# Four transformer layers with self-attention, context attention and gated MLP blocks

A Trainium2 kernel in raw Bass, and a series of changes to it. Each change is traced through the code, then its result is given.

The kernel runs a list of sections (`Norm`, `Small`, `Big`, `Cross`, `Mlp`), and every engine walks that list in its own instruction stream. The tensor engine fills numbered work items in two PSUM buffers, `work[0]` and `work[1]`; `work_full` counts filled items, and `work_free[slot]` counts items released by the scalar or vector engine. Scores go through `st`, exponentials are taken on the scalar engine, weighted values collect in `oacc`, and in `Big` the gpsimd engine adds the exponentials into `psum` for the denominators. `Small` handles four quads of heads inside numbered units, while `Big` and `Cross` handle eight pairs, with the next pair prepared during the current one. Semaphore waits order the engines, and their values come from item, unit and step numbers that the engines compute from the same section objects.

## The inputs

The reference program's inputs, by name, type and shape:

~~~text
x: float32 [2, 512, 128]
ctx_768: float32 [2, 77, 96]
mask_BxS_bf0: bool [2, 512]
mask_BxS2_bf0: bool [2, 77]
L0_xattn_ln1_w: float32 [128]
L0_xattn_ln1_b: float32 [128]
L0_xattn_qkv_w: float32 [128, 384]
L0_xattn_qkv_b: float32 [384]
L0_xattn_proj_w: float32 [128, 128]
L0_xattn_proj_b: float32 [128]
L0_xattn_ln2_w: float32 [128]
L0_xattn_ln2_b: float32 [128]
L0_xattn_q_w: float32 [128, 128]
L0_xattn_q_b: float32 [128]
L0_xattn_k_w: float32 [96, 128]
L0_xattn_k_b: float32 [128]
L0_xattn_v_w: float32 [96, 128]
L0_xattn_v_b: float32 [128]
L0_xattn_out_w: float32 [128, 128]
L0_xattn_out_b: float32 [128]
L0_xattn_ln3_w: float32 [128]
L0_xattn_ln3_b: float32 [128]
L0_xattn_mlp1_w: float32 [128, 512]
L0_xattn_mlp1_b: float32 [512]
L0_xattn_mlp2_w: float32 [512, 128]
L0_xattn_mlp2_b: float32 [128]
L1_xattn_Wq: float32 [128, 128]
L1_xattn_bq: float32 [128]
L1_xattn_Wk: float32 [96, 128]
L1_xattn_bk: float32 [128]
L1_xattn_Wv: float32 [96, 128]
L1_xattn_bv: float32 [128]
L1_xattn_Wo: float32 [128, 128]
L1_xattn_bo: float32 [128]
L1_xattn_ln_g: float32 [128]
L1_xattn_ln_b: float32 [128]
L1_xattn_W1: float32 [128, 512]
L1_xattn_b1: float32 [512]
L1_xattn_W2: float32 [512, 128]
L1_xattn_b2: float32 [128]
L2_xattn_ln1_g: float32 [128]
L2_xattn_ln1_b: float32 [128]
L2_xattn_ln2_g: float32 [128]
L2_xattn_ln2_b: float32 [128]
L2_xattn_ln3_g: float32 [128]
L2_xattn_ln3_b: float32 [128]
L2_xattn_sa_wq: float32 [128, 1024]
L2_xattn_sa_wk: float32 [128, 1024]
L2_xattn_sa_wv: float32 [128, 1024]
L2_xattn_sa_wo: float32 [1024, 128]
L2_xattn_sa_bo: float32 [128]
L2_xattn_ca_wq: float32 [128, 1024]
L2_xattn_ca_wk: float32 [96, 1024]
L2_xattn_ca_wv: float32 [96, 1024]
L2_xattn_ca_wo: float32 [1024, 128]
L2_xattn_ca_bo: float32 [128]
L2_xattn_ff_w1: float32 [128, 1024]
L2_xattn_ff_b1: float32 [1024]
L2_xattn_ff_w2: float32 [512, 128]
L2_xattn_ff_b2: float32 [128]
L3_xattn_ln1_g: float32 [128]
L3_xattn_ln1_b: float32 [128]
L3_xattn_ln2_g: float32 [128]
L3_xattn_ln2_b: float32 [128]
L3_xattn_ln3_g: float32 [128]
L3_xattn_ln3_b: float32 [128]
L3_xattn_a1_wq: float32 [128, 1024]
L3_xattn_a1_wk: float32 [128, 1024]
L3_xattn_a1_wv: float32 [128, 1024]
L3_xattn_a1_wo: float32 [1024, 128]
L3_xattn_a1_bo: float32 [128]
L3_xattn_a2_wq: float32 [128, 1024]
L3_xattn_a2_wk: float32 [96, 1024]
L3_xattn_a2_wv: float32 [96, 1024]
L3_xattn_a2_wo: float32 [1024, 128]
L3_xattn_a2_bo: float32 [128]
L3_xattn_ff_w1: float32 [128, 1024]
L3_xattn_ff_b1: float32 [1024]
L3_xattn_ff_w2: float32 [512, 128]
L3_xattn_ff_b2: float32 [128]
~~~

## The kernel

This version passes the check below. Parts that the changes do not touch are left out, as marked.

~~~python
from contextlib import ExitStack
import concourse.bass as bass
from concourse import mybir
F32 = mybir.dt.float32
F32R = mybir.dt.float32r
BF16 = mybir.dt.bfloat16
U8 = mybir.dt.uint8
ALU = mybir.AluOpType
ACT = mybir.ActivationFunctionType
AX = mybir.AxisListType
P = 128
B = 2
T = 512
D = 128
N = B * T
TILES = N // P
QT = T // P
S = 77
SP_ = 78
DC = 96
H = 16
HS = 8
HB = 64
F = 512
FT = F // P
QUADS = H // 4
PAIRS = H // 2
ROWS = 32
ROW_MAX = 24
ROW_MASK = 25
BIG = 1e30
EPS = 1e-5
LN_NAMES = ["l0n1", "l0n2", "l0n3", "l1n", "l2n1", "l2n2", "l2n3", "l3n1", "l3n2", "l3n3"]
COLS = {}
for _n in LN_NAMES:
    COLS[_n + "g"] = len(COLS)
    COLS[_n + "b"] = len(COLS)
_c = len(COLS)
for _n, _k in (("l0m", FT), ("l1m", FT), ("l2m", 2 * FT), ("l3m", 2 * FT),
               ("l0saq", QUADS), ("l0sak", QUADS), ("l0caq", QUADS), ("l0cak", QUADS),
               ("l1caq", QUADS), ("l1cak", QUADS), ("nselq", 1), ("nselk", 1)):
    COLS[_n] = _c
    _c += _k
NCOLS = _c
ROW_NAMES = ["l0sao", "l0cao", "l1cao", "l2sao", "l2cao", "l3sao", "l3cao",
             "l0b2", "l1b2", "l2b2", "l3b2", "l0sav", "l0cav", "l1cav"]
ROWV = {n: i for i, n in enumerate(ROW_NAMES)}
WTS = {}
_c = 0
LOADS = [("l0sa",), ("l0ca", "l0m"), ("l1ca", "l1m"), ("l2m",), ("l3m",)]
LOAD_AT = []
for _g in LOADS:
    LOAD_AT.append(_c)
    for _n in _g:
        if _n.endswith("a"):
            for _p, _k in (("q", QUADS * P), ("k", QUADS * P), ("v", D), ("o", D)):
                WTS[_n + _p] = _c
                _c += _k
        else:
# ... lines 60 to 62 left out
            _c += F
LOAD_AT.append(_c)
NWTS = _c
class Item:
    def __init__(self, c, n=None, per=0):
        a, m, self.i = n if n is not None else (0, 0, None)
        self.c, self.step = c + per * a, per * m
        assert self.step % 2 == 0
    def _value(self, c, step):
        return c if self.i is None else self.i * step + c
    @property
    def slot(self):
        return self.c % 2
    def full(self):
        return self._value(self.c + 1, self.step)
    def free(self):
        return self._value(self.c // 2 + 1, self.step // 2)
    def vacant(self):
        return self._value(self.c // 2, self.step // 2)
    def first(self):
        return self.i is None and self.c < 2
def count(c, n, per):
    a, m, i = n
    return c + per * a if i is None else i * (per * m) + (c + per * a)
class Small:
    def __init__(self, name, causal, ctx, masked, into, base):
        self.name, self.causal, self.ctx, self.masked, self.into = name, causal, ctx, masked, into
        self.kt = 1 if ctx else QT
        self.kw = S if ctx else P
        self.m_list = ([(b, tp, None) for b in range(B) for tp in range(2)] if ctx else
                       [(b, hp, qt) for b in range(B) for hp in range(2) for qt in range(QT)])
        self.units = [(b, kt, hp) for b in range(B) for kt in range(self.kt) for hp in range(2)]
        self.first = [("V", 0, 0), ("Q", 0, 0), ("K", 0, 0)] + [("M", 0, k) for k in range(len(self.m_list))] \
            + [("T", 0, 0), ("Q", 1, 0), ("K", 1, 0)]
        order = list(self.first)
        for n in range(QUADS):
            order += sum(self.with_units(n), [])
        order += [("N", QUADS - 1, 0), ("A", 0, 0), ("O", 0, 0)]
        self.items = {k: Item(base["item"] + i) for i, k in enumerate(order)}
        self.unit0, self.o0, self.qk0, self.mrow0 = base["unit"], base["o"], base["qk"], base["mrow"]
        base["item"] += len(order)
        base["unit"] += QUADS * len(self.units)
        base["o"] += QUADS * 2
        base["qk"] += QUADS * 2
        base["mrow"] += QUADS
    def with_units(self, n):
        sched = [[] for _ in self.units]
        if n:
            sched[1].append(("N", n - 1, 0))
        if n + 1 < QUADS:
            ms, last = len(self.m_list), 2 if self.ctx else 11
            for u in range(1, last + 1):
                sched[u] += [("M", n + 1, k) for k in range(ms * (u - 1) // last, ms * u // last)]
            sched[last + 1].append(("T", n + 1, 0))
        if n + 2 < QUADS:
            sched[min(last + 2, len(sched) - 1)].append(("Q", n + 2, 0))
            sched[min(last + 3, len(sched) - 1)].append(("K", n + 2, 0))
        return sched
class Big:
    ctx, kt, kw, g, ms = False, QT, P, B * QT, B * QT
    np = 3 + ms + 1
    PREP = [0, 2] + list(range(4, np + 2))
    FIN = [1, 3]
    T = np - 1
    ADDS = B * (QT - 1)
    def __init__(self, name, base):
        self.name = name
        self.item0, self.unit0, self.o0 = base["item"], base["unit"], base["o"]
        self.hi0, self.w0, self.free_from = base["hi"], base["w"], base["big_end"]
        self.turn = self.np + 2
        self.turns0 = self.item0 + 2 * self.np
        base["item"] = self.turns0 + self.turn * (PAIRS - 2) + 4
        base["big_end"] = base["item"] - 1
        self.add0 = base["add"]
        self.w0s = self.add0 // self.ADDS
        base["add"] += 0 if self.ctx else PAIRS * self.ADDS
        base["unit"] += PAIRS * self.g
        base["o"] += PAIRS * 2
        base["hi"] += PAIRS * (1 if self.ctx else 2)
        base["w"] += PAIRS
    def prep(self, n, k):
        if n in ((0, 0, None), (1, 0, None)):
            return Item(self.item0 + n[0] * self.np + k)
        return Item(self.turns0 - 2 * self.turn + self.PREP[k], n, self.turn)
    def fin(self, n, k):
        if n in ((PAIRS - 2, 0, None), (PAIRS - 1, 0, None)):
            return Item(self.turns0 + self.turn * (PAIRS - 2) + 2 * (n[0] - PAIRS + 2) + k)
        return Item(self.turns0 + self.FIN[k], n, self.turn)
    def loaded(self, n, per):
        a, m, i = n
        c = per * ((self.w0 + a) // 2 + 1)
        return c if i is None else i * (per * m // 2) + c
class Cross(Big):
    ctx, kt, kw, g, ms = True, 1, S, B, B
    np = 6
    PREP = [1, 2, 3, 4, 5, 7]
    FIN = [0, 6]
    T = 5
class Norm:
    def __init__(self, name, src, base, split=False):
        self.name, self.src, self.split = name, src, split
        self.item0 = base["item"]
        base["item"] += 2
class Mlp:
    def __init__(self, name, gated, base):
        self.name, self.gated = name, gated
        self.item0 = base["item"]
        self.per = 2 if gated else 1
        base["item"] += FT * self.per + 1
    def gate(self, f):
        return Item(self.item0 + f * self.per)
    def up(self, f):
        return Item(self.item0 + f * self.per + 1)
    def out(self):
        return Item(self.item0 + FT * self.per)
def plan():
    base = dict(item=0, unit=0, o=0, qk=0, mrow=0, hi=0, w=0, big_end=None, add=0)
    return [
        Norm("l0n1", "x", base), Small("l0sa", True, False, True, "x", base),
        Norm("l0n2", "x", base), Small("l0ca", False, True, True, "x", base),
# ... lines 183 to 192 left out
def pair_steps(eng, body):
    body((0, 0, None), 0, True, False)
    with eng.Fori(0, (PAIRS - 2) // 2) as i:
        body((1, 2, i), 1, False, False)
        body((2, 2, i), 0, False, False)
    body((PAIRS - 1, 0, None), (PAIRS - 1) % 2, False, True)
def shift(n, by):
    return (n[0] + by, n[1], n[2])
def program(nc, x_in, ctx_in, tmask_row, tmask_col, cmask_row, cmask_col, cols_in, rows_in, wts_in, big_in, out):
    sections = plan()
    with ExitStack() as ctx:
        def sb(name, shape, dt=F32):
            return ctx.enter_context(nc.sbuf_tensor(name, shape, dt))
        def sem(name):
            return ctx.enter_context(nc.semaphore(name))
# ... lines 208 to 212 left out
        cols = sb("cols", [P, NCOLS])
        rows = sb("rows", [P, len(ROW_NAMES), D])
        wts = sb("wts", [P, NWTS])
        ident = sb("ident", [P, P])
# ... lines 217 to 234 left out
        with nc.sbuf_tensor("vs", [P, TILES, H, ROWS], F32) as vs:
# ... lines 236 to 267 left out
        st = ctx.enter_context(nc.psum_tensor("st", [P, 2, 512], F32))
        oacc = ctx.enter_context(nc.psum_tensor("oacc", [P, 2, 512], F32))
        work = [ctx.enter_context(nc.psum_tensor(f"work{i}", [P, 2, 512], F32)) for i in range(2)]
# ... lines 271 to 298 left out
        MADE = 22
# ... lines 300 to 302 left out
        def _(sp):
# ... lines 304 to 315 left out
            def load_pairs(s):
                wq, wk, wv, wo = big_in[s.name]
                kr = DC if s.ctx else D
                def load(n, buf, before):
# ... lines 320 to 326 left out
                    if before is not None:
                        sp.wait_ge(work_full, s.fin(before, 1).full())
                    sp.dma_start(bigw[:, buf, 3, :], wo[bass.ds(at, P), :]).then_inc(wo_loaded[buf], 16)
                if s.free_from is not None:
                    sp.wait_ge(work_full, Item(s.free_from).full())
                load((0, 0, None), 0, None)
                load((1, 0, None), 1, None)
# ... lines 334 to 343 left out
            last = sections[-1].out()
            sp.wait_ge(work_free[last.slot], last.free())
            sp.dma_start(out.rearrange("(t p) d -> p t d", p=P), x_res[:]).then_inc(stored, 16)
            sp.wait_ge(stored, 16)
        @block.gpsimd
        def _(pool):
# ... lines 350 to 381 left out
            def add_up(s):
                def body(n, buf, first, last):
                    if not first:
                        pool.wait_ge(work_full, s.fin(shift(n, -1), 0).full())
                        pool.sem_inc(pool_gate, 1)
                    for b in range(B):
                        for kt in range(1, QT):
                            g, step = b * QT + kt, b * (QT - 1) + kt
                            pool.wait_ge(exp_done, count(s.unit0 + g + 1, n, s.g))
                            pool.sem_inc(pool_gate, 1)
                            total = psum[:, b, :].rearrange("p (h q) -> p h q", h=2)
                            one = big_probs[(g - 1) % 4] if kt == 1 else total
                            if kt > 1:
                                pool.wait_ge(added, count(s.add0 + step - 1, n, s.ADDS))
                                pool.sem_inc(pool_gate, 1)
                            pool.tensor_tensor(total, one, big_probs[g % 4], ALU.add).then_inc(added, 1)
# ... lines 398 to 402 left out
        def _(pe):
# ... lines 404 to 407 left out
            def taken(it):
                pe.wait_ge(work_free[it.slot], it.free())
# ... lines 410 to 452 left out
            def small(s):
                kr = DC if s.ctx else D
                wv = wts[0:kr, WTS[s.name + "v"]:WTS[s.name + "v"] + D]
                def prepare(item):
                    what, n, k = item
                    it, buf = s.items[item], n % 2
                    if what == "Q":
                        w = open_item(it)
                        mm = both_halves(w, wts[:, WTS[s.name + "q"] + n * P:WTS[s.name + "q"] + (n + 1) * P], hT)
                    elif what == "K":
                        w = open_item(it)
                        wk = wts[0:kr, WTS[s.name + "k"] + n * P:WTS[s.name + "k"] + (n + 1) * P]
                        if s.ctx:
                            mm = pe.matmul(w[:, 0, 0:B * SP_], wk, ctxT[:], start=True, stop=not s.masked)
                            if s.masked:
                                mm = pe.matmul(w[:, 0, 0:B * SP_], mask_sel[:], cmask[:], start=False, stop=True)
                        else:
                            mm = both_halves(w, wk, hT, lambda b: pe.matmul(
                                w[:, b, :], mask_sel[:], tmask[:, b * T:(b + 1) * T], start=False, stop=True))
                    elif what == "M":
                        if k == 0:
                            pe.wait_ge(qk_done, s.qk0 + 2 * n + 2)
                        w = open_item(it)
                        b, part, qt = s.m_list[k]
                        if s.ctx:
                            for i in range(2):
                                q0 = b * T + (2 * part + i) * P
                                mm = pe.matmul(w[:, i, 0:4 * SP_], qs[:, buf, q0:q0 + P],
                                               ks[buf][:, :, b * SP_:(b + 1) * SP_], start=True, stop=True)
                        else:
                            keys, q0 = (qt + 1) * P, b * T + qt * P
                            for hh in range(2):
                                pe.matmul(w[:, hh, 0:keys], qs[:, buf, q0:q0 + P],
                                          ks[buf][:, 2 * part + hh, b * T:b * T + keys], start=True, stop=False,
                                          skip_group_check=True)
                                mm = pe.matmul(w[:, hh, qt * P:keys], ident_bf[:], after_q[:], start=False, stop=True,
                                               skip_group_check=True)
                    elif what == "N":
                        w = open_item(it)
                        pe.wait_ge(o_taken, s.o0 + 2 * n + 2)
                        for t in range(TILES):
                            mm = pe.transpose(w[:, t // QT, (t % QT) * P:(t % QT + 1) * P], onT[:, t * P:(t + 1) * P],
                                              ident[:])
                    else:
                        for k in (1, 2):
                            taken(s.items["M", n, len(s.m_list) - k])
                        w = open_item(it)
                        for t in range(TILES):
                            mm = pe.transpose(w[0:4, t // QT, (t % QT) * P:(t % QT + 1) * P], mneg[:, t, 0:4], ident[:])
                    mm.then_inc(work_full, 1)
# ... lines 503 to 549 left out
                prepare(("N", QUADS - 1, 0))
                taken(s.items["N", QUADS - 1, 0])
                transpose_out(s.items["A", 0, 0])
                project_out(s.items["O", 0, 0], s.items["A", 0, 0], wts[:, WTS[s.name + "o"]:WTS[s.name + "o"] + D])
# ... lines 554 to 567 left out
            def weigh_self(s, n, buf, g):
                b, kt = divmod(g, s.kt)
                pe.wait_ge(exp_done, count(s.unit0 + g + 1, n, s.g))
                if kt == 0:
                    pe.wait_ge(o_taken, count(s.o0 + b - 1, n, 2))
                for h in range(2):
                    mm = pe.matmul(oacc[h * HB:(h + 1) * HB, b, :], vb[:, buf, b * QT + kt, h, 0:HB], big_probs[g % 4][:, h, :],
                                   start=(kt == 0), stop=(kt == s.kt - 1), skip_group_check=True, tile_position=(0, h * HB))
                if kt == s.kt - 1:
                    mm.then_inc(o_full, 1)
            def finish(s, n, buf, k):
                if k == 0 and not s.ctx:
                    pe.wait_ge(added, count(s.add0 + s.ADDS, n, s.ADDS))
                    w = open_item(s.fin(n, 0))
                    for b in range(B):
                        for h in range(2):
                            mm = pe.matmul(w[h * HB:(h + 1) * HB, b, :], ones[:], psum[:, b, h * T:(h + 1) * T],
                                           start=True, stop=True, skip_group_check=True, tile_position=(0, h * HB))
                    mm.then_inc(work_full, 1)
                elif k == 0:
                    pe.wait_ge(o_taken, count(s.o0 + 2, n, 2))
                    transpose_out(s.fin(n, 0))
                else:
                    pe.wait_ge(wo_loaded[buf], s.loaded(n, 16))
                    if not s.ctx:
                        pe.wait_ge(scaled, count(s.w0s + 1, n, 1))
                    project_out(s.fin(n, 1), s.fin(n, 0), bigw[:, buf, 3, :])
            def max_rows(s, n):
                taken(s.prep(n, s.T - 1))
# ... lines 597 to 601 left out
            def big(s):
                def prepare(n, buf, k):
                    wq, wk, wv = bigw[:, buf, 0, :], bigw[:, buf, 1, :], bigw[:, buf, 2, :]
                    it = s.prep(n, k)
                    if k == s.T:
                        max_rows(s, n)
                        return
                    if k == 0:
                        pe.wait_ge(wqkv_loaded[buf], s.loaded(n, 48))
                    if k == 2:
                        values(it, wv, False)
                        return
                    w = open_item(it)
                    if k < 2:
                        mm = both_halves(w, wq if k == 0 else wk, hT)
                    else:
                        if k == 3:
                            taken(s.prep(n, 1))
                            if s.prep(n, 0).slot != s.prep(n, 1).slot:
                                taken(s.prep(n, 0))
                        b, t = divmod(k - 3, QT)
                        q0 = b * T + t * P
                        for h in range(2):
                            mm = pe.matmul(w[:, h, :], q1[:, buf, h, q0:q0 + P],
                                           k1[:, buf, h, b * T:(b + 1) * T], start=True, stop=True)
                    mm.then_inc(work_full, 1)
                def scores(n, buf, g):
                    b, kt = divmod(g, s.kt)
                    if g == 0:
                        taken(s.prep(n, s.T))
                    pe.wait_ge(exp_done, count(s.unit0 + g, n, s.g))
                    kc = b * T + kt * P
                    for h in range(2):
                        pe.matmul(st[:, h, :], k1[:, buf, h, kc:kc + P], q1[:, buf, h, b * T:(b + 1) * T],
                                  start=True, stop=False)
                        mm = pe.matmul(st[:, h, :], k2[:, buf, h, kc:kc + P], q2[:, buf, h, b * T:(b + 1) * T],
                                       start=False, stop=True)
                    mm.then_inc(st_full, 1)
                def body(n, buf, first, last):
                    nxt, prev, other = shift(n, 1), shift(n, -1), 1 - buf
                    with_unit = [[0, "A"], [], [1], ["O"], [2, 3], [4, 5], [6, 7, 8], [9, 10]]
                    for g in range(s.g):
                        scores(n, buf, g)
                        if g and g < s.g - 1:
                            weigh_self(s, n, buf, g - 1)
                        for k in with_unit[g]:
                            if k in ("A", "O"):
                                if not first:
                                    finish(s, prev, other, "AO".index(k))
                            elif not last:
                                prepare(nxt, other, k)
                    weigh_self(s, n, buf, s.g - 2)
                    if not last:
                        prepare(nxt, other, s.T)
                    weigh_self(s, n, buf, s.g - 1)
                pe.wait_ge(big_ready, 5)
                for k in range(s.np):
                    prepare((0, 0, None), 0, k)
                pair_steps(pe, body)
                finish(s, (PAIRS - 1, 0, None), 1, 0)
                finish(s, (PAIRS - 1, 0, None), 1, 1)
            def cross(s):
                def prepare(n, buf, k):
                    it = s.prep(n, k)
                    if k == 0:
                        pe.wait_ge(wqkv_loaded[buf], s.loaded(n, 48))
                        w = open_item(it)
                        mm = pe.matmul(w[:, 0, 0:B * SP_], bigw[0:DC, buf, 1, :], ctxT[:], start=True, stop=True)
                    elif k == 1:
                        values(it, bigw[0:DC, buf, 2, :], True)
                        return
                    elif k == 2:
                        taken(s.prep(n, 0))
                        w = open_item(it)
                        mm = pe.matmul(w[:, 0, 0:2 * B * SP_], bigw[:, buf, 0, :], kz[:].rearrange("p h c -> p (h c)"),
                                       start=True, stop=True)
                    elif k < s.T:
                        b = k - 3
                        w = open_item(it)
                        if b == 0:
                            taken(s.prep(n, 2))
                        for t in range(QT):
                            q0 = b * T + t * P
                            mm = pe.matmul(w[:, t // 2, (t % 2) * 2 * SP_:(t % 2 + 1) * 2 * SP_], h_hi[:, q0:q0 + P],
                                           g_hi.rearrange("p (h b c) -> p b h c", h=2, b=B)[:, b], start=True, stop=True)
                    else:
                        max_rows(s, n)
                        return
                    mm.then_inc(work_full, 1)
                def scores(n, b):
                    if b == 0:
                        taken(s.prep(n, s.T))
                    pe.wait_ge(exp_done, count(s.unit0 + b, n, s.g))
                    q = slice(b * T, (b + 1) * T)
                    for h in range(2):
                        c = slice((h * B + b) * SP_, (h * B + b) * SP_ + S)
                        passes = [(g_hi[:, c], h_hi[:, q]), (g_hi[:, c], h_lo[:, q]), (g_lo[:, c], h_hi[:, q]),
                                  (sel[:, h, 0:S], mrow[:, q])]
                        for i, (keys, queries) in enumerate(passes):
                            mm = pe.matmul(st[0:S, h, :], keys, queries, start=(i == 0), stop=(i == len(passes) - 1))
                    mm.then_inc(st_full, 1)
                def body(n, buf, first, last):
                    nxt, prev, other = shift(n, 1), shift(n, -1), 1 - buf
                    scores(n, 0)
                    if not first:
                        finish(s, prev, other, 0)
                    if not last:
                        prepare(nxt, other, 0)
                    scores(n, 1)
                    if not last:
                        prepare(nxt, other, 1)
                        prepare(nxt, other, 2)
                    weigh(s, n, buf, 0)
                    if not last:
                        prepare(nxt, other, 3)
                        prepare(nxt, other, 4)
                    if not first:
                        finish(s, prev, other, 1)
                    if not last:
                        prepare(nxt, other, s.T)
                    weigh(s, n, buf, 1)
                for k in range(s.np):
                    prepare((0, 0, None), 0, k)
                pe.wait_ge(h_split, 1 if s.name == "l2ca" else 2)
                pair_steps(pe, body)
                finish(s, (PAIRS - 1, 0, None), 1, 0)
                finish(s, (PAIRS - 1, 0, None), 1, 1)
            def mlp(s):
                w1, w2 = WTS[s.name + "1"], WTS[s.name + "2"]
# ... lines 731 to 770 left out
        def _(act):
# ... lines 772 to 774 left out
            def norm(s):
# ... lines 776 to 778 left out
                for k in range(2):
                    it = Item(s.item0 + k)
                    w = filled(it)
                    dst = hT[:, k * T:(k + 1) * T]
                    if s.name:
                        g, b = COLS[s.name + "g"], COLS[s.name + "b"]
                        ins = act.activation(dst, w[:, 0, :], ACT.Identity, bias=cols[:, b:b + 1], scale=cols[:, g:g + 1])
                        if s.split:
                            ins = act.activation(h_hi[:, k * T:(k + 1) * T], w[:, 0, :], ACT.Identity,
                                                 bias=cols[:, b:b + 1], scale=cols[:, g:g + 1])
                    else:
                        ins = act.activation(dst, w[:, 0, :], ACT.Copy)
# ... lines 791 to 794 left out
            def small(s):
                def prepare(item):
                    what, n, _ = item
                    it = s.items[item]
                    if what in "QK":
                        k = "QK".index(what)
                        j = s.qk0 + 2 * n + k
                        w = filled(it)
                        if j >= 2:
                            act.wait_ge(qk_done, j - 1)
                        c = COLS[s.name + what.lower()] + n
                        if k == 1 and s.ctx:
                            dst, src = full[:, j % 2, 0:B * SP_], w[:, 0, 0:B * SP_]
                        else:
                            dst, src = full[:, j % 2, :], w[:, :, :]
                        act.activation(dst, src, ACT.Identity, bias=cols[:, c:c + 1])
                        rounded = half[:, j % 2, 0:dst.shape[-1]].bitcast(F32R)
                        act.activation(rounded, src, ACT.Identity, bias=cols[:, c:c + 1]).then_inc(work_free[it.slot], 1)
                    elif what == "T":
                        w = filled(it)
                        if n or s.mrow0:
                            act.wait_ge(mrow_done, 16 * (s.mrow0 + n))
                        act.activation(mT[:, :], w[0:4, :, :], ACT.Copy).then_inc(work_free[it.slot], 1)
                def take(n, b):
                    act.wait_ge(o_full, s.o0 + 2 * n + b + 1)
                    act.activation(onT[:, b * T:(b + 1) * T], oacc[:, b, :], ACT.Copy).then_inc(o_taken, 1)
                for item in s.first:
                    prepare(item)
                for n in range(QUADS):
                    for u, items in enumerate(s.with_units(n)):
                        b, kt, hp = s.units[u]
                        g = s.unit0 + n * len(s.units) + u
                        q0 = kt * P if s.causal else 0
                        act.wait_ge(st_full, g + 1)
                        act.activation(probs[g % 4][0:s.kw, :, q0:T], st[0:s.kw, :, q0:T], ACT.Exp,
                                       scale=HS ** -0.5).then_inc(exp_done, 1)
                        for item in items:
                            prepare(item)
                        if u == s.kt * 2 + (0 if s.ctx else 1):
                            take(n, 0)
                    take(n, 1)
                take_out(s.items["A", 0, 0])
            def exp_unit(s, n, g):
                act.wait_ge(st_full, count(s.unit0 + g + 1, n, s.g))
                act.activation(big_probs[(s.unit0 + g) % (2 if s.ctx else 4)][0:s.kw], st[0:s.kw, :, :], ACT.Exp,
                               scale=HB ** -0.5).then_inc(exp_done, 1)
            def take(s, n, b):
                act.wait_ge(o_full, count(s.o0 + b + 1, n, 2))
                act.activation(raw[:, b * T:(b + 1) * T], oacc[:, b, :], ACT.Copy).then_inc(o_taken, 1)
            def big(s):
                def prepare(n, buf, k):
                    it = s.prep(n, k)
                    w = filled(it)
                    if k < 2:
                        dst = q2 if k == 0 else k1
                        act.activation(dst[0:HB, buf, 0, :], w[0:HB, :, :], ACT.Copy).then_inc(hi_done, 1)
                        act.activation(dst[HB:P, buf, 1, :], w[HB:P, :, :], ACT.Copy).then_inc(hi_done, 1)
                    elif k == 2:
                        act.activation(vb[:, buf, :, :, 0:HB], w[:, :, :].rearrange("p b (t h d) -> p (b t) h d", h=2, d=HB),
                                       ACT.Copy).then_inc(work_free[it.slot], 1)
                    else:
                        act.activation(q2[HB:HB + 1, buf, 0, :], w[0:1, :, :], ACT.Copy)
                        act.activation(q2[0:1, buf, 1, :], w[HB:HB + 1, :, :], ACT.Copy).then_inc(work_free[it.slot], 1)
                act.wait_ge(big_ready, 5)
                for k in (0, 1, 2, s.T):
                    prepare((0, 0, None), 0, k)
                def body(n, buf, first, last):
                    nxt, prev, other = shift(n, 1), shift(n, -1), 1 - buf
                    with_unit = {0: 0, 2: 1, 4: 2}
                    for g in range(s.g):
                        b, kt = divmod(g, QT)
                        if b or not first:
                            step = max(kt, 1) if b else max(kt, 1) + QT - 1 - s.ADDS
                            act.wait_ge(added, count(s.add0 + step, n, s.ADDS))
                            act.sem_inc(act_gate, 1)
                        exp_unit(s, n, g)
                        if g == QT + 1:
                            if not first:
                                act.wait_ge(scaled, count(s.w0s, n, 1))
                                act.sem_inc(act_gate, 1)
                            take(s, n, 0)
                        if g in with_unit and not last:
                            prepare(nxt, other, with_unit[g])
                    if not last:
                        prepare(nxt, other, s.T)
                    take(s, n, 1)
                pair_steps(act, body)
            def cross(s):
                def prepare(n, buf, k):
                    it = s.prep(n, k)
                    w = filled(it)
                    if k == 0:
                        act.activation(kz[0:HB, 0, :], w[0:HB, 0, 0:B * SP_], ACT.Copy)
                        act.activation(kz[HB:P, 1, :], w[HB:P, 0, 0:B * SP_], ACT.Copy).then_inc(work_free[it.slot], 1)
                    elif k == 1:
                        act.activation(vb[0:S, buf, 0:B, :, 0:HB], w[0:S, :, 0:D].rearrange("p b (h d) -> p b h d", h=2),
                                       ACT.Copy).then_inc(work_free[it.slot], 1)
                    elif k == 2:
                        act.activation(g_hi, w[:, 0, 0:2 * B * SP_], ACT.Copy).then_inc(hi_done, 2)
                    else:
                        act.activation(mrow, w[0:HB + 1, :, :], ACT.Copy).then_inc(work_free[it.slot], 1)
                for k in (0, 1, 2, s.T):
                    prepare((0, 0, None), 0, k)
                def body(n, buf, first, last):
                    nxt, prev, other = shift(n, 1), shift(n, -1), 1 - buf
                    exp_unit(s, n, 0)
                    if not first:
                        take_out(s.fin(prev, 0))
                    if not last:
                        prepare(nxt, other, 0)
                    exp_unit(s, n, 1)
                    if not last:
                        prepare(nxt, other, 1)
                        prepare(nxt, other, 2)
                        prepare(nxt, other, s.T)
                pair_steps(act, body)
                take_out(s.fin((PAIRS - 1, 0, None), 0))
            def mlp(s):
                c = COLS[s.name]
# ... lines 914 to 939 left out
        def _(dve):
# ... lines 941 to 948 left out
            def row(name, k=TILES):
                return rows[:, ROWV[name], :].unsqueeze(1).to_broadcast([P, k, D])
            def tiles(ap):
                return ap.rearrange("p b (t d) -> p (b t) d", d=D)
# ... lines 953 to 979 left out
            def small(s):
# ... lines 981 to 1031 left out
                split(0)
                for k in range(len(s.m_list)):
                    largest(0, k)
                for n in range(QUADS):
                    if n + 1 < QUADS:
                        if n:
                            dve.wait_ge(st_full, s.unit0 + n * len(s.units))
                        split(n + 1)
                    for u, items in enumerate(s.with_units(n)):
                        for item in items:
                            if item[0] == "M":
                                largest(n + 1, item[2])
                            elif item[0] == "N":
                                divide_small(n - 1)
                divide_small(QUADS - 1)
                add_out(s.items["O", 0, 0], s.into, s.name + "o")
            def divide(s, steps0, n, b):
                dve.wait_ge(o_full, count(s.o0 + b + 1, n, 2))
                o = oacc[:, :, 0:QT * (HB + 1)].rearrange("p h (t c) -> p h t c", t=QT)
                r = recip[:].rearrange("p a t h -> p (a t h)")[:, 0:2 * QT].rearrange("p (h t) -> p h t", h=2)
                dve.reciprocal(r, o[:, :, :, HB]).then_inc(vec, 1)
                dve.wait_ge(vec, count(steps0 + b + 1, n, 2))
                for h in range(2):
                    ins = dve.tensor_tensor(on[:, b * QT:(b + 1) * QT, h * HB:(h + 1) * HB], o[:, h, :, 0:HB],
                                            r[:, h, :].unsqueeze(2).to_broadcast([P, QT, HB]), ALU.mult)
                ins.then_inc(o_taken, 1)
            def scale(s, steps0, n):
                it = s.fin(n, 0)
                w = filled(it)
                blocks = den_t.rearrange("p (k c) -> p k c", c=32)
                dve.transpose(den_t, w[:, :, :].rearrange("p b c -> p (b c)")).then_inc(work_free[it.slot], 1)
                dve.wait_ge(work_free[it.slot], it.free())
                dve.reciprocal(den_c[:], blocks[:, :, 0]).then_inc(vec, 1)
                dve.wait_ge(vec, count(steps0 + 1, n, 2))
                dve.transpose(den_r, den_c[:].unsqueeze(2).to_broadcast([P, N // 32, 32])).then_inc(vec, 1)
                dve.wait_ge(vec, count(steps0 + 2, n, 2))
                dve.wait_ge(o_taken, count(s.o0 + 2, n, 2))
                dve.tensor_tensor(onT[:], raw, den_r, ALU.mult).then_inc(scaled, 1)
            def sum_out(s, n):
                it = s.fin(n, 1)
                w = filled(it)
                dve.tensor_tensor(x_res[:], x_res[:], tiles(w[:, :, :]), ALU.add).then_inc(work_free[it.slot], 1)
                dve.wait_ge(work_free[it.slot], it.free())
            def big(s):
                steps0 = steps[0]
                def prepare(n, buf, k):
                    it = s.prep(n, k)
                    if k < 2:
                        dve.wait_ge(hi_done, count(2 * (s.hi0 + k + 1), n, 4))
                        w = work[it.slot]
                        for h, r in ((0, slice(0, HB)), (1, slice(HB, P))):
                            other = slice(HB, P) if h == 0 else slice(0, HB)
                            if k == 0:
                                hi, lo = q2[r, buf, h, :], q1[other, buf, h, :]
                            else:
                                hi, lo = k1[r, buf, h, :], k2[r, buf, h, :]
                            dve.tensor_tensor(lo.rearrange("p (b c) -> p b c", b=2), w[r, :, :],
                                              hi.rearrange("p (b c) -> p b c", b=2).bitcast(F32), ALU.subtract)
                            ins = dve.tensor_copy(q1[r, buf, h, :] if k == 0 else k1[other, buf, h, :], hi)
                        ins.then_inc(work_free[it.slot], 1)
                    else:
                        w = filled(it)
                        dve.tensor_reduce(mneg[:, k - 3, 0:HB + 1:HB], w[:, :, :], AX.X, ALU.max,
                                          negate=True).then_inc(work_free[it.slot], 1)
                ms = list(range(3, 3 + s.ms))
                dve.wait_ge(big_ready, 5)
                for k in [0, 1] + ms:
                    prepare((0, 0, None), 0, k)
                def body(n, buf, first, last):
                    nxt, prev, other = shift(n, 1), shift(n, -1), 1 - buf
                    if not last:
                        prepare(nxt, other, 0)
                    if not first:
                        scale(s, steps0, prev)
                    if not last:
                        prepare(nxt, other, 1)
                    if not first:
                        sum_out(s, prev)
                    if not last:
                        for k in ms:
                            prepare(nxt, other, k)
                pair_steps(dve, body)
                scale(s, steps0, (PAIRS - 1, 0, None))
                steps[0] += 2 * PAIRS
                sum_out(s, (PAIRS - 1, 0, None))
            def cross(s):
                steps0 = steps[0]
                before = Item(s.item0 - 1)
                dve.wait_ge(work_free[before.slot], before.free())
                dve.tensor_tensor(h_lo, hT[:], h_hi.bitcast(F32), ALU.subtract).then_inc(h_split, 1)
                def prepare(n, k):
                    it = s.prep(n, k)
                    if k == 2:
                        dve.wait_ge(hi_done, count(2 * (s.hi0 + 1), n, 2))
                        w = work[it.slot]
                        dve.tensor_tensor(g_lo, w[:, 0, 0:2 * B * SP_], g_hi.bitcast(F32),
                                          ALU.subtract).then_inc(work_free[it.slot], 1)
                    else:
                        w = filled(it)
                        b = k - 3
                        src = w[:, :, 0:4 * SP_].rearrange("p a (t h c) -> p a t h c", t=2, h=2)[..., 0:S]
                        dst = mneg[:, b * QT:(b + 1) * QT, 0:HB + 1:HB].rearrange("p (a t) h -> p a t h", a=2)
                        dve.tensor_reduce(dst, src, AX.X, ALU.max, negate=True).then_inc(work_free[it.slot], 1)
                for k in (2, 3, 4):
                    prepare((0, 0, None), k)
                def body(n, buf, first, last):
                    nxt, prev = shift(n, 1), shift(n, -1)
                    if not last:
                        prepare(nxt, 2)
                    divide(s, steps0, n, 0)
                    if not last:
                        prepare(nxt, 3)
                        prepare(nxt, 4)
                    if not first:
                        sum_out(s, prev)
                    divide(s, steps0, n, 1)
                pair_steps(dve, body)
                steps[0] += 2 * PAIRS
                sum_out(s, (PAIRS - 1, 0, None))
            def mlp(s):
                if s.gated:
# ... lines 1153 to 1195 left out
def kernel(**a):
    import numpy as np
    import concourse.bacc as bacc
    from concourse import mybir as mb
    from concourse.bass_utils import run_bass_kernel_spmd as run
    f = {k: np.asarray(v) for k, v in a.items()}
    def norm_names(layer, i):
        return {"l0": ("L0_xattn_ln%d_w" % i, "L0_xattn_ln%d_b" % i), "l1": ("L1_xattn_ln_g", "L1_xattn_ln_b")}.get(
            layer, ("%s_xattn_ln%d_g" % (layer.upper(), i), "%s_xattn_ln%d_b" % (layer.upper(), i)))
    cols = np.zeros((P, NCOLS), np.float32)
    for name in LN_NAMES:
        g, b = norm_names(name[:2], int(name[3:] or 1))
# ... lines 1208 to 1272 left out
    for n, v in arrays.items():
        arrays[n] = np.ascontiguousarray(v)
        ap[n] = nc.dram_tensor(n, v.shape, mb.dt.from_np(v.dtype), kind="ExternalInput").ap()
    out = nc.dram_tensor("out", (N, D), mb.dt.float32, kind="ExternalOutput").ap()
# ... lines 1277 to 1282 left out
~~~

## The check

Each version is built for the chip and then run in the instruction-level simulator with its race detector on. The run must end, and the outputs must be finite and agree with the reference within bounds. A version can fail by a data race (a PSUM bank conflict among them), a semaphore race, a deadlock, NaN or inf, wrong values, a read of memory that it has not written, or a refusal by the build. The simulator fills memory that was never written with NaN and refuses most reads of bytes that still belong to an earlier tile.

## Change 1, to the kernel above

~~~diff
--- before.py
+++ after.py
@@ -121,8 +121,9 @@
 class Big:
     ctx, kt, kw, g, ms = False, QT, P, B * QT, B * QT
     np = 3 + ms + 1
-    PREP = [0, 2] + list(range(4, np + 2))
-    FIN = [1, 3]
+    PREP = [0, 1, 2, 3] + list(range(5, np + 1))
+    OUT = 4
+    LEAD = 1
     T = np - 1
     ADDS = B * (QT - 1)
     def __init__(self, name, base):
@@ -130,8 +131,8 @@
         self.item0, self.unit0, self.o0 = base["item"], base["unit"], base["o"]
         self.hi0, self.w0, self.free_from = base["hi"], base["w"], base["big_end"]
         self.turn = self.np + 2
-        self.turns0 = self.item0 + 2 * self.np
-        base["item"] = self.turns0 + self.turn * (PAIRS - 2) + 4
+        self.turns0 = self.item0 + 2 * self.np + self.LEAD
+        base["item"] = self.turns0 + self.turn * (PAIRS - 2) + 4 - self.LEAD
         base["big_end"] = base["item"] - 1
         self.add0 = base["add"]
         self.w0s = self.add0 // self.ADDS
@@ -145,9 +146,12 @@
             return Item(self.item0 + n[0] * self.np + k)
         return Item(self.turns0 - 2 * self.turn + self.PREP[k], n, self.turn)
     def fin(self, n, k):
-        if n in ((PAIRS - 2, 0, None), (PAIRS - 1, 0, None)):
-            return Item(self.turns0 + self.turn * (PAIRS - 2) + 2 * (n[0] - PAIRS + 2) + k)
-        return Item(self.turns0 + self.FIN[k], n, self.turn)
+        end = self.turns0 + self.turn * (PAIRS - 2)
+        if n == (PAIRS - 1, 0, None):
+            return Item(end + 1 + k)
+        if k == 0:
+            return Item(self.turns0 - 1, n, self.turn)
+        return Item(end) if n == (PAIRS - 2, 0, None) else Item(self.turns0 + self.OUT, n, self.turn)
     def loaded(self, n, per):
         a, m, i = n
         c = per * ((self.w0 + a) // 2 + 1)
@@ -157,7 +161,12 @@
     np = 6
     PREP = [1, 2, 3, 4, 5, 7]
     FIN = [0, 6]
+    LEAD = 0
     T = 5
+    def fin(self, n, k):
+        if n in ((PAIRS - 2, 0, None), (PAIRS - 1, 0, None)):
+            return Item(self.turns0 + self.turn * (PAIRS - 2) + 2 * (n[0] - PAIRS + 2) + k)
+        return Item(self.turns0 + self.FIN[k], n, self.turn)
 class Norm:
     def __init__(self, name, src, base, split=False):
         self.name, self.src, self.split = name, src, split
@@ -639,26 +648,26 @@
                     mm.then_inc(st_full, 1)
                 def body(n, buf, first, last):
                     nxt, prev, other = shift(n, 1), shift(n, -1), 1 - buf
-                    with_unit = [[0, "A"], [], [1], ["O"], [2, 3], [4, 5], [6, 7, 8], [9, 10]]
+                    with_unit = [[0], [1], [2], [3, "O"], [4], [5, 6], [7, 8], [9, 10]]
                     for g in range(s.g):
                         scores(n, buf, g)
                         if g and g < s.g - 1:
                             weigh_self(s, n, buf, g - 1)
                         for k in with_unit[g]:
-                            if k in ("A", "O"):
+                            if k == "O":
                                 if not first:
-                                    finish(s, prev, other, "AO".index(k))
+                                    finish(s, prev, other, 1)
                             elif not last:
                                 prepare(nxt, other, k)
                     weigh_self(s, n, buf, s.g - 2)
                     if not last:
                         prepare(nxt, other, s.T)
                     weigh_self(s, n, buf, s.g - 1)
+                    finish(s, n, buf, 0)
                 pe.wait_ge(big_ready, 5)
                 for k in range(s.np):
                     prepare((0, 0, None), 0, k)
                 pair_steps(pe, body)
-                finish(s, (PAIRS - 1, 0, None), 1, 0)
                 finish(s, (PAIRS - 1, 0, None), 1, 1)
             def cross(s):
                 def prepare(n, buf, k):
@@ -860,7 +869,7 @@
                     prepare((0, 0, None), 0, k)
                 def body(n, buf, first, last):
                     nxt, prev, other = shift(n, 1), shift(n, -1), 1 - buf
-                    with_unit = {0: 0, 2: 1, 4: 2}
+                    with_unit = {0: 0, 1: 1, 2: 2}
                     for g in range(s.g):
                         b, kt = divmod(g, QT)
                         if b or not first:
@@ -1101,17 +1110,15 @@
                     nxt, prev, other = shift(n, 1), shift(n, -1), 1 - buf
                     if not last:
                         prepare(nxt, other, 0)
-                    if not first:
-                        scale(s, steps0, prev)
-                    if not last:
                         prepare(nxt, other, 1)
+                        prepare(nxt, other, ms[0])
                     if not first:
                         sum_out(s, prev)
                     if not last:
-                        for k in ms:
+                        for k in ms[1:]:
                             prepare(nxt, other, k)
+                    scale(s, steps0, n)
                 pair_steps(dve, body)
-                scale(s, steps0, (PAIRS - 1, 0, None))
                 steps[0] += 2 * PAIRS
                 sum_out(s, (PAIRS - 1, 0, None))
             def cross(s):
~~~

The change renumbers the `Big` work items and issues each pair's denominator matmul and `scale` at the end of that pair's own body. Two things are to be checked: whether the item numbers from `prep` and `fin` match the order in which the tensor engine fills `work`, and whether `onT`, `raw` and `psum` are each overwritten only after the previous pair's last reader.

`PREP` is now 0 to 3 and 5 to 12, `OUT` is 4, a turn has 14 items and `turns0` is `item0 + 25`. Body 0 prepares pair 1 as `item0 + 12` to `item0 + 23`, and `finish(s, n, buf, 0)` then takes `turns0 - 1`, which is `item0 + 24`. Body 1 takes offsets 0 to 3, "O" at 4, 5 to 12, and `fin(1, 0)` at 13; body 2 starts at 14. After `fin(6, 0)` at `end - 1` come `end`, `end + 1` and `end + 2`. No number is skipped or repeated. "O" needs offset 2's slot, which the scalar engine frees after unit 2, and the tensor engine is by then in unit 3.

Before rewriting `psum`, gpsimd waits for `s.fin(shift(n, -1), 0).full()`. Before `take(s, n, 0)` overwrites `raw`, the scalar engine waits for `scaled` at `w0s + n`, so pairs 0 to n - 1 have been read. `scale` writes `onT` behind `sum_out(s, prev)`, which waits for the item filled by the previous projection. The Trainium skill's page "TensorE: Matmul & The Clock Gate" has matmuls complete in program order, so that projection's reads are over.

Verdict: it passes the check.

Result: the version passed the check.

## Change 2, on top of change 1

This one passes the check and is taken as given; a later change starts from it.

~~~diff
--- before.py
+++ after.py
@@ -107,16 +107,17 @@
         base["mrow"] += QUADS
     def with_units(self, n):
         sched = [[] for _ in self.units]
+        m0, m1, t, q, k, o = (0,1,2,3,3,2) if self.ctx else (3,12,13,14,15,2)
+        if n + 1 < QUADS:
+            ms = len(self.m_list)
+            for u in range(m0, m1 + 1):
+                sched[u] += [("M", n + 1, i) for i in range(ms * (u - m0) // (m1 + 1 - m0), ms * (u + 1 - m0) // (m1 + 1 - m0))]
+            sched[t].append(("T", n + 1, 0))
         if n:
-            sched[1].append(("N", n - 1, 0))
-        if n + 1 < QUADS:
-            ms, last = len(self.m_list), 2 if self.ctx else 11
-            for u in range(1, last + 1):
-                sched[u] += [("M", n + 1, k) for k in range(ms * (u - 1) // last, ms * u // last)]
-            sched[last + 1].append(("T", n + 1, 0))
+            sched[o].append(("N", n - 1, 0))
         if n + 2 < QUADS:
-            sched[min(last + 2, len(sched) - 1)].append(("Q", n + 2, 0))
-            sched[min(last + 3, len(sched) - 1)].append(("K", n + 2, 0))
+            sched[q].append(("Q", n + 2, 0))
+            sched[k].append(("K", n + 2, 0))
         return sched
 class Big:
     ctx, kt, kw, g, ms = False, QT, P, B * QT, B * QT
~~~

## Change 3, on top of change 1

~~~diff
--- before.py
+++ after.py
@@ -1110,15 +1110,17 @@
                     nxt, prev, other = shift(n, 1), shift(n, -1), 1 - buf
                     if not last:
                         prepare(nxt, other, 0)
+                    if not first:
+                        scale(s, steps0, prev)
+                    if not last:
                         prepare(nxt, other, 1)
-                        prepare(nxt, other, ms[0])
                     if not first:
                         sum_out(s, prev)
                     if not last:
-                        for k in ms[1:]:
+                        for k in ms:
                             prepare(nxt, other, k)
-                    scale(s, steps0, n)
                 pair_steps(dve, body)
+                scale(s, steps0, (PAIRS - 1, 0, None))
                 steps[0] += 2 * PAIRS
                 sum_out(s, (PAIRS - 1, 0, None))
             def cross(s):
~~~

The change has the vector engine run `scale` for the previous pair inside the next body, after `prepare(nxt, other, 0)`, and `sum_out` before all of `ms`. Two things are to be checked: whether the `work_free` and `work_full` waits can all be met when the vector engine takes items in this order, and whether `raw` and `onT` keep one pair's values until their readers finish.

In a turn the tensor engine fills offsets 0, 1, 2, 3 and then "O" at 4; offset -1 is `fin(prev, 0)`, filled at the end of the previous body. The vector engine now takes 0, -1, 1, 4, 3, 5. For offset 0 the vector engine waits only for the scalar engine's step 0 after unit 0. `scale` then frees -1, which offset 1 needs in unit 1. Offset 3 needs 1, and offset 4 needs 2, freed by the scalar engine after unit 2. Offsets 3 and 4 lie in different slots, so `sum_out` gets its item while 3 is still held, and 5 waits for 3, freed next. In the last body `scale` frees `end - 1` for `fin(7, 0)` at `end + 1`.

`scale` awaits `o_taken` at two per pair, so both halves of `raw` are written. `take(s, n, 0)` awaits `scaled` at `w0s + n`, raised by the instruction that reads `raw`; that `scale` needs nothing past unit 0 of body n. For `onT`, `scale` of pair n stands in body n + 1, or after the loop for pair 7, behind body n's `sum_out` of pair n - 1, which has waited for that pair's filled projection.

Verdict: it passes the check.

Result: the version passed the check.

## Change 4, on top of change 2

~~~diff
--- before.py
+++ after.py
@@ -107,7 +107,7 @@
         base["mrow"] += QUADS
     def with_units(self, n):
         sched = [[] for _ in self.units]
-        m0, m1, t, q, k, o = (0,1,2,3,3,2) if self.ctx else (3,12,13,14,15,2)
+        m0, m1, t, q, k, o = (1,1,1,2,3,1) if self.ctx else (1,9,10,11,13,1)
         if n + 1 < QUADS:
             ms = len(self.m_list)
             for u in range(m0, m1 + 1):
~~~

The change alters the unit numbers in `Small.with_units`, placing most items earlier and, for context attention, all "M" items, "T" and "N" in unit 1. Two things are to be checked: whether "T" transposes `mneg` only after every `largest` of that quad has written it, and whether the "N" item's waits on `o_taken` and `work_free` can be met behind the "M" and "T" items.

Context unit 1 now lists M0 to M3, "T" and "N". Before transposing, "T" runs `taken(s.items["M", n, len(s.m_list) - k])` for k = 1 and 2: the two last M items, which are neighbours and so lie in different slots. `free()` is `c // 2 + 1`, a count that a slot reaches only after every earlier item in it is released, so all four are covered. In self-attention M14 and M15 fall in unit 9, and "T" in unit 10 makes the same two waits. The vector engine calls `largest` in list order and needs no later scalar unit for it.

"N" of quad n - 1 awaits `o_taken` at `o0 + 2n`. The scalar engine issues `take(n - 1, 1)` before unit 0 of quad n, so M and "T" cannot delay it. Two numbers before "N" stands M3 in context, and "K" from the previous quad's unit 13 in self-attention. In quad 3 it is context "T" or self-attention M15 from quad 2. All are released without "N". "N" also sits one unit earlier than in the version it starts from, while `take(n, 0)` stays put.

Verdict: it passes the check.

Result: the version passed the check.

## Change 5, on top of change 1

~~~diff
--- before.py
+++ after.py
@@ -869,7 +869,7 @@
                     prepare((0, 0, None), 0, k)
                 def body(n, buf, first, last):
                     nxt, prev, other = shift(n, 1), shift(n, -1), 1 - buf
-                    with_unit = {0: 0, 1: 1, 2: 2}
+                    with_unit = {0: 0, 2: 1, 4: 2}
                     for g in range(s.g):
                         b, kt = divmod(g, QT)
                         if b or not first:
~~~

The change moves the scalar engine's preparation steps 1 and 2 in `big` from units 1 and 2 to units 2 and 4. Two things are to be checked: whether steps 0 and 1 are released in time for the tensor engine's `taken` waits at step 3, and whether `open_item` in `finish(s, prev, other, 1)` gets its `work_free` count without needing a later `st_full`.

At step 3, in unit 3, the tensor engine calls `taken` for `prep(n, 1)` and, the slots being different, for `prep(n, 0)`. The scalar engine raises `hi_done` for step 0 after unit 0 and for step 1 after unit 2. Scores of units 0 to 3 are already issued, and the vector engine takes steps 0 and 1 first in its body. Both releases arrive, and offset 3, which reuses offset 1's slot, is opened.

Next in unit 3 is "O". In body 1 it fills `fin(0, 1)`, offset 4, whose slot was last used by offset 2, the values of step 2. Its `vacant()` is `c // 2`, and the release still missing is the scalar engine's `then_inc` on the copy into `vb`, now placed after unit 4.

The scalar engine must pass `exp_unit(s, n, 4)` first, which for pair 1 waits for `st_full` at `unit0 + 13`. The tensor engine has raised it to `unit0 + 12`: eight for pair 0 and units 0 to 3 of pair 1. `scores(n, buf, 4)` stands behind "O". "O" waits for step 2, step 2 for unit 4's scores, and those scores for "O".

Verdict: it deadlocks.

Result: the version deadlocked.

~~~text
DeadlockException: Deadlock detected!
simulate(): machine quiescent with 7 timeline(s) still parked — deadlock:
  Core 0: PE waits for ACT, ACT waits for PE.
  The program has branches, so an instruction said to be still to come may never run.
  Core 0: PE is stuck at I-2724 (EventSemaphore, just before kernel.py:449): work_free0 (Sem114) is 101 and must be >= 102. ACT I-5332 (Activation, kernel.py:862) would add 1, but comes 2 instructions after I-5328, where ACT is stuck; 89 more instructions would add to it.
  Core 0: ACT is stuck at I-5328 (Activation, kernel.py:848): st_full (Sem116) is 108 and must be >= 109. PE I-2650 (Matmult, kernel.py:646) adds 1 on each pass of its loop, and PE is stuck in that loop at I-2724; 71 more instructions would add to it.
[cut]
~~~
